# A change to a kernel

A Trainium2 kernel in Tile. Each change is traced through the code before it is run; then its result is given, and at the end why.

## The inputs

From the reference program:

~~~python
kernel_name = 'mk_recurrent_d1_jaxref_r4_1ce301'
~~~

The reference program's inputs, by name, type and shape:

~~~text
L0_attn_x: float32 [2, 2048, 256]
L0_attn_W_qkv: float32 [768, 256]
L0_attn_W_proj: float32 [256, 256]
L0_attn_b_proj: float32 [256]
L0_attn_ln_gamma: float32 [256]
L0_attn_ln_beta: float32 [256]
L0_attn_spatial_centers: float32 [256, 2]
L0_ffn_wqkv: float32 [2, 256, 1536]
L0_ffn_q_scale: float32 [2, 64]
L0_ffn_k_scale: float32 [2, 64]
L0_ffn_wo: float32 [2, 512, 256]
L0_ffn_ln_g: float32 [2, 256]
L0_ffn_ln_b: float32 [2, 256]
L0_ffn_w1: float32 [2, 256, 1364]
L0_ffn_b1: float32 [2, 1364]
L0_ffn_w2: float32 [2, 682, 256]
L0_ffn_b2: float32 [2, 256]
~~~

## The kernel

This version passes the check below. Parts that the changes do not touch are left out, as marked.

~~~python
from contextlib import ExitStack
import numpy as np
import concourse.bass as bass
import concourse.tile as tile
from concourse import mybir
from concourse._compat import with_exitstack
from concourse.bass_isa import ReduceOp
from concourse.masks import make_identity
F32 = mybir.dt.float32
AF = mybir.ActivationFunctionType
ALU = mybir.AluOpType
AX = mybir.AxisListType
PSUM = bass.MemoryType.PSUM
B, N, D = 2, 2048, 256
P = 128
NT = N // P
CH = 512
NCH = N // CH
TPC = CH // P
EPS = 1e-5
NG, GH, HD, HP = 4, 4, 16, 32
NC_SP = 256
DEPTH, H2, HD2, INNER = 2, 8, 64, 512
HID = 682
NM = (HID + P - 1) // P
MASKED = -1e30
@with_exitstack
def gated_recurrent_kernel(ctx: ExitStack, tc: tile.TileContext, t: dict, out: bass.AP):
    nc = tc.nc
    xf = t["x"].rearrange("b n d -> (b n) d")
    x_ch = xf.rearrange("(c t p) d -> c p t d", t=TPC, p=P)
    out_ch = out.rearrange("b n d -> (b n) d").rearrange("(c t p) d -> c p t d", t=TPC, p=P)
    const = ctx.enter_context(tc.tile_pool(name="const", bufs=1))
    ident = const.tile([P, P], F32, name="ident")
    make_identity(nc, ident)
    eps_t = const.tile([P, 1], F32, name="eps_t")
    nc.gpsimd.memset(eps_t, EPS)
    mean_w = const.tile([P, P], F32, name="mean_w")
    nc.gpsimd.memset(mean_w, 1.0 / D)
    vecs = const.tile([P, DEPTH, 2 * NM + 6], F32, name="vecs")
    nc.scalar.dma_start(vecs, t["vecs"])
    b2_row = const.tile([P, D], F32, name="b2_row")
    nc.scalar.dma_start(b2_row, t["b2"][DEPTH - 1 : DEPTH, :].to_broadcast([P, D]))
    xA = [const.tile([P, 2, N + 1], F32, name=f"xA{b}") for b in range(B)]
    for b in range(B):
        nc.gpsimd.memset(xA[b][:, :, 0:1], 0.0)
    dram = ctx.enter_context(tc.tile_pool(name="dram", bufs=1, space=bass.MemoryType.DRAM))
    s_out = [dram.tile([P, TPC, D], F32, name=f"s_out{c}") for c in range(B * NCH)]
    with tc.tile_pool(name="s", bufs=1) as sp:
        s_all = sp.tile([P, B * NT, D], F32, name="s_all")
        norms(tc, t, xA, s_all, ident, eps_t, x_ch)
        global_attention(tc, t, xA, s_all, s_out, ident)
    ffn_branch(tc, t, xA, s_out, ident, eps_t, mean_w, vecs, b2_row, x_ch, out_ch)
def norms(tc, t, xA, s_all, ident, eps_t, x_ch):
    nc = tc.nc
    with tc.tile_pool(name="ln", bufs=2) as lp, tc.tile_pool(name="ln1", bufs=1) as lp1, tc.tile_pool(
        name="ln_ps", bufs=4, space=PSUM
    ) as lps:
        gam = lp1.tile([P, D], F32, name="gam")
        nc.scalar.dma_start(gam, t["ln_gamma"][None, :].to_broadcast([P, D]))
        bet = lp1.tile([P, D], F32, name="bet")
        nc.scalar.dma_start(bet, t["ln_beta"][None, :].to_broadcast([P, D]))
        bpr = lp1.tile([P, D], F32, name="bpr")
        nc.scalar.dma_start(bpr, t["b_proj"][None, :].to_broadcast([P, D]))
        nc.vector.tensor_add(bet, bet, bpr)
        def stats(src, c, tag):
            mv = lp.tile([P, TPC, 2], F32, tag=f"mv{tag}", name=f"mv{tag}_{c}")
            for i in range(TPC):
                st = lp.tile([P, 6], F32, tag=f"st{tag}", name=f"st{tag}_{c}_{i}", bufs=4)
                nc.vector.bn_stats(st, src[:, i, :])
                nc.vector.bn_aggr(mv[:, i, :], st)
            rs = lp.tile([P, TPC], F32, tag=f"rs{tag}", name=f"rs{tag}_{c}")
            nc.scalar.activation(rs, mv[:, :, 1], AF.Sqrt, bias=eps_t)
            nc.vector.reciprocal(rs, rs)
            return mv, rs
        for c in range(B * NCH):
            b, cc = divmod(c, NCH)
            xt = lp.tile([P, TPC, D], F32, tag="xt", name=f"xt_{c}", bufs=3)
            nc.sync.dma_start(xt, x_ch[c])
            mv, rs = stats(xt, c, "a")
            xn = lp.tile([P, TPC, D], F32, tag="xn", name=f"xn_{c}")
            for i in range(TPC):
                nc.vector.tensor_scalar(
                    xn[:, i, :], xt[:, i, :], mv[:, i, 0:1], rs[:, i : i + 1], ALU.subtract, ALU.mult
                )
            for k in range(2):
                pt = lps.tile([P, CH], F32, tag="pt", name=f"pt_{c}_{k}")
                for i in range(TPC):
                    nc.tensor.transpose(pt[:, i * P : (i + 1) * P], xn[:, i, k * P : (k + 1) * P], ident)
                nc.scalar.copy(xA[b][:, k, 1 + cc * CH : 1 + (cc + 1) * CH], pt)
            mv, rs = stats(xn, c, "b")
            sl = s_all[:, c * TPC : (c + 1) * TPC, :]
            for i in range(TPC):
                nc.vector.tensor_scalar(
                    sl[:, i, :], xn[:, i, :], mv[:, i, 0:1], rs[:, i : i + 1], ALU.subtract, ALU.mult
                )
            nc.gpsimd.tensor_mul(sl, sl, gam[:, None, :].to_broadcast([P, TPC, D]))
            nc.gpsimd.tensor_add(sl, sl, bet[:, None, :].to_broadcast([P, TPC, D]))
def spatial_bias(tc, t, pool):
    nc = tc.nc
    bias = pool.tile([P, 2, NC_SP], F32, name="bias")
    bias_last = pool.tile([1, NC_SP], F32, name="bias_last")
    with tc.tile_pool(name="sb", bufs=1) as sp:
        cb = sp.tile([P, NC_SP, 2], F32, name="cb")
        nc.sync.dma_start(
            cb.rearrange("p n c -> p (n c)"),
            t["centers"].rearrange("n c -> (n c)")[None, :].to_broadcast([P, 2 * NC_SP]),
        )
        cp = sp.tile([P, 3, 2], F32, name="cp")
        nc.gpsimd.memset(cp, 0.0)
        nc.sync.dma_start(cp[1:P, 0, :], t["centers"][0 : P - 1, :])
        nc.sync.dma_start(cp[:, 1, :], t["centers"][P - 1 : 2 * P - 1, :])
        nc.sync.dma_start(cp[0:1, 2, :], t["centers"][2 * P - 1 : 2 * P, :])
        dy = sp.tile([P, NC_SP], F32, name="dy")
        for kt in range(3):
            rows = P if kt < 2 else 1
            d = bias[:, kt, :] if kt < 2 else bias_last
            nc.vector.tensor_scalar(d, cb[:rows, :, 0], cp[:rows, kt, 0:1], None, ALU.subtract)
            nc.vector.tensor_mul(d, d, d)
            nc.vector.tensor_scalar(dy[:rows], cb[:rows, :, 1], cp[:rows, kt, 1:2], None, ALU.subtract)
            nc.vector.tensor_mul(dy[:rows], dy[:rows], dy[:rows])
            nc.vector.tensor_add(d, d, dy[:rows])
            nc.scalar.activation(d, d, AF.Sqrt)
        nc.vector.memset(bias[0:1, 0, :], 0.0)
        mx = sp.tile([P, 1], F32, name="mx")
        nc.vector.tensor_reduce(mx, bias.rearrange("p k n -> p (k n)"), AX.X, ALU.max)
        mx1 = sp.tile([1, 1], F32, name="mx1")
        nc.vector.tensor_reduce(mx1, bias_last, AX.X, ALU.max)
        nc.vector.tensor_max(mx[0:1], mx[0:1], mx1)
        mxa = sp.tile([P, 1], F32, name="mxa")
        nc.gpsimd.partition_all_reduce(mxa, mx, P, ReduceOp.max)
        on = sp.tile([P, 1], F32, name="on")
        nc.vector.tensor_scalar(on, mxa, 1e-6, -0.1, ALU.is_gt, ALU.mult)
        co = sp.tile([P, 1], F32, name="co")
        nc.vector.tensor_scalar_max(co, mxa, 1e-6)
        nc.vector.reciprocal(co, co)
        nc.vector.tensor_mul(co, co, on)
        nc.vector.tensor_scalar_mul(bias, bias, co)
        nc.vector.tensor_scalar_mul(bias_last, bias_last, co[0:1])
    return bias, bias_last
PATTERN = (
    "S0 S3 P1 P2 S0 P3 V V P2 P0 S3 S1 P1 P0 S3 S2 P1 S0 S2 P3 X P3 P0 S1 S2 X S1 P0 P2 S3 S1 S0 P2 P3 V V P1 S2"
).split()
SPAN = 4
LEAD = 4
LAG = 2
NB = 4
def global_attention(tc, t, xA, s_all, s_out, ident):
    nc = tc.nc
    with ExitStack() as ctx:
        cp = ctx.enter_context(tc.tile_pool(name="ga_c", bufs=1))
        bias, bias_last = spatial_bias(tc, t, cp)
        p2 = ctx.enter_context(tc.tile_pool(name="ga_2", bufs=2))
        psr = ctx.enter_context(tc.tile_pool(name="ps_r", bufs=1, space=PSUM))
        w = {}
        for n in ("wq", "wk", "wv"):
            w[n] = cp.tile([P, 2, NG * P], F32, name=n)
            nc.scalar.dma_start(w[n], t[n])
        wp = cp.tile([P, NG, D], F32, name="wp")
        nc.scalar.dma_start(wp, t["wp"])
        ones = cp.tile([P, 2 * P + 1], F32, name="ones")
        nc.scalar.dma_start(ones, t["ones"])
        ones_row, ones_col = ones[:, P : 2 * P], ones[:, 2 * P :]
        negm = [cp.tile([P, TPC * GH, HP], F32, name=f"negm{i}") for i in range(2)]
        for m in negm:
            nc.gpsimd.memset(m, 0.0)
        ctx.enter_context(tc.manual_schedule())
        units = [(b, g, qc) for b in range(B) for g in range(NG) for qc in range(NCH)]
        groups = [(b, g) for b in range(B) for g in range(NG)]
        turn = {"s": 0, "p": 0}
        def bank(name, shape=(P, CH), ring="s"):
            turn[ring] += 1
            return psr.tile(list(shape), F32, tag=f"{ring}{turn[ring] % NB}", name=name)
        qkv = {}
        def open_group(gi):
            b, g = groups[gi]
            qkv[gi] = (
                p2.tile([P, N], F32, tag="qT", name=f"qT_{b}_{g}"),
                p2.tile([P, N], F32, tag="kT", name=f"kT_{b}_{g}"),
                p2.tile([P, NT, P], F32, tag="v", name=f"v_{b}_{g}"),
            )
        def prep_qk(gi, n, c):
            b, g = groups[gi]
            dst = qkv[gi][0 if n == "wq" else 1][:, c * CH : (c + 1) * CH]
            ps = bank(f"pp_{b}_{g}_{c}_{n}")
            for k in range(2):
                nc.tensor.matmul(
                    ps, w[n][:, k, g * P : (g + 1) * P], xA[b][:, k, 1 + c * CH : 1 + (c + 1) * CH],
                    start=(k == 0), stop=(k == 1),
                )
            if n == "wq":
                nc.scalar.activation(dst, ps, AF.Copy, scale=HD ** -0.5)
            else:
                nc.scalar.activation(dst, ps, AF.Identity, bias=ones_col)
        def prep_v(gi, c):
            b, g = groups[gi]
            ps = bank(f"pv_{b}_{g}_{c}", (P, TPC, P))
            for i in range(TPC):
                at = 1 + c * CH + i * P
                for k in range(2):
                    nc.tensor.matmul(
                        ps[:, i, :], xA[b][:, k, at : at + P], w["wv"][:, k, g * P : (g + 1) * P],
                        start=(k == 0), stop=(k == 1),
                    )
            nc.vector.tensor_add(
                qkv[gi][2][:, c * TPC : (c + 1) * TPC, :], ps, ones_row[:, None, :].to_broadcast([P, TPC, P])
            )
        def prep_pieces(gi):
            return (
                [lambda: open_group(gi)]
                + [(lambda c=c: prep_qk(gi, "wk", c)) for c in range(NCH)]
                + [(lambda c=c: prep_qk(gi, "wq", c)) for c in range(NCH)]
                + [(lambda c=c: prep_v(gi, c)) for c in range(NCH)]
            )
        mxs, qas = {}, {}
        taken = [0] * GH
        def max_piece(j):
            n, at = divmod(taken[j], TPC * NCH)
            if n >= len(units):
                return
            taken[j] += 1
            i, c = divmod(at, NCH)
            b, g, qc = units[n]
            qT, kT, _ = qkv[b * NG + g]
            if n not in mxs:
                mxs[n] = p2.tile([P, TPC * GH, NCH], F32, tag="mx", name=f"mx_{n}")
            rows = slice(j * HP, (j + 1) * HP)
            ps = bank(f"pm_{n}_{i}_{c}_{j}", ring="p")
            q0 = qc * CH + i * P
            nc.tensor.matmul(
                ps, qT[rows, q0 : q0 + P], kT[rows, c * CH : (c + 1) * CH], start=True, stop=True
            )
            nc.vector.tensor_reduce(mxs[n][:, i * GH + j, c : c + 1], ps, AX.X, ALU.max)
            if all(x >= (n + 1) * TPC * NCH for x in taken):
                nc.vector.tensor_reduce(negm[n % 2][:, :, HD : HD + 1], mxs[n], AX.X, ALU.max, negate=True)
                others.insert(0, lambda: augment(n))
        def augment(n):
            b, g, qc = units[n]
            nm = negm[n % 2]
            ps = bank(f"pn_{n}")
            for i in range(TPC):
                nc.tensor.transpose(
                    ps[:, i * P : (i + 1) * P],
                    nm[:, i * GH : (i + 1) * GH, :].rearrange("p j d -> p (j d)"),
                    ident,
                )
            qas[n] = p2.tile([P, CH], F32, tag="qa", name=f"qa_{n}")
            nc.vector.tensor_add(qas[n], qkv[b * NG + g][0][:, qc * CH : (qc + 1) * CH], ps)
        es = {}
        scored = [0] * GH
        summed = [0]
        pos, os = {}, {}
        def score_piece(j):
            n, kt = divmod(scored[j], NT)
            if n >= len(units):
                return
            scored[j] += 1
            b, g, qc = units[n]
            kT = qkv[b * NG + g][1]
            rows = slice(j * HP, (j + 1) * HP)
            ps = bank(f"ps_{n}_{kt}_{j}")
            nc.tensor.matmul(ps, kT[rows, kt * P : (kt + 1) * P], qas[n][rows, :], start=True, stop=True)
            if qc == 0 and kt < 3:
                bt = bias[:, kt, :] if kt < 2 else bias_last
                m = bt.shape[0]
                nc.vector.tensor_add(ps[:m, 1 : 1 + NC_SP], ps[:m, 1 : 1 + NC_SP], bt)
            e = p2.tile([P, CH], F32, tag="e", name=f"e_{n}_{kt}_{j}", bufs=20)
            nc.scalar.activation(e, ps, AF.Exp)
            es[n, kt, j] = e
        def sum_piece():
            n, kt = divmod(summed[0] - LAG, NT)
            summed[0] += 1
            if n < 0 or n >= len(units):
                return
            b, g, qc = units[n]
            v = qkv[b * NG + g][2]
            if kt % 2 == 0:
                pos[n] = bank(f"po_{n}_{kt}", ring="p")
            for j in range(GH):
                nc.tensor.matmul(
                    pos[n][j * HP : (j + 1) * HP, :], v[:, kt, j * HP : (j + 1) * HP], es.pop((n, kt, j)),
                    start=(kt % 2 == 0), stop=(kt % 2 == 1),
                )
            if kt == 1:
                os[n] = p2.tile([P, CH], F32, tag="o", name=f"o_{n}")
                nc.scalar.copy(os[n], pos.pop(n))
            elif kt % 2 == 1:
                part = p2.tile([P, CH], F32, tag="part", name=f"part_{n}_{kt}", bufs=3)
                nc.scalar.copy(part, pos.pop(n))
                nc.gpsimd.tensor_add(os[n], os[n], part)
            if kt == NT - 1:
                after.append(lambda: others.insert(0, lambda: sums(n, os.pop(n))))
        def sums(n, o):
            ps = bank(f"pd_{n}", (P, TPC, P))
            for i in range(TPC):
                nc.tensor.transpose(ps[:, i, :], o[:, i * P : (i + 1) * P], ident)
            rd = p2.tile([P, TPC, GH, 1], F32, tag="rd", name=f"rd_{n}")
            nc.vector.reciprocal(
                rd, ps.rearrange("p i (j d) -> p i j d", d=HP)[:, :, :, HD : HD + 1]
            )
            rb = p2.tile([P, TPC, GH, HP], F32, tag="rb", name=f"rb_{n}", bufs=1)
            nc.gpsimd.tensor_copy(rb, rd.to_broadcast([P, TPC, GH, HP]))
            others.insert(0, lambda: normalize(n, o, rb))
        def normalize(n, o, rb):
            ps = bank(f"pr_{n}")
            for i in range(TPC):
                nc.tensor.transpose(
                    ps[:, i * P : (i + 1) * P], rb[:, i].rearrange("p j d -> p (j d)"), ident
                )
            nc.vector.tensor_mul(o, o, ps)
            others[:0] = [lambda: project(n, o, 0), lambda: project(n, o, 2)]
        def project(n, o, i):
            b, g, qc = units[n]
            ps = bank(f"px_{n}_{i}", (P, 2, D))
            for ii in range(2):
                nc.tensor.matmul(
                    ps[:, ii, :], o[:, (i + ii) * P : (i + ii + 1) * P], wp[:, g, :], start=True, stop=True
                )
            at = b * NT + qc * TPC + i
            nc.vector.tensor_add(s_all[:, at : at + 2, :], s_all[:, at : at + 2, :], ps)
            if g == NG - 1 and i:
                nc.sync.dma_start(s_out[b * NCH + qc], s_all[:, at - 2 : at + 2, :])
        others, after = [], []
        for f in prep_pieces(0):
            f()
        for _ in range(TPC * NCH + LEAD):
            for j in range(GH):
                max_piece(j)
        while others:
            others.pop(0)()
        periods = len(units) * NT // SPAN + 1
        prep_from = {}
        for n, (b, g, qc) in enumerate(units):
            gi = b * NG + g
            if qc == 0 and gi + 1 < len(groups):
                prep_from[n * NT // SPAN + 1] = gi + 1
        prep = []
        for at in range(periods + 1):
            if at in prep_from:
                prep = prep_pieces(prep_from[at])
                prep.pop(0)()
            for f in after:
                f()
            after.clear()
            for op in PATTERN:
                if op[0] == "P":
                    max_piece(int(op[1]))
                elif op[0] == "S":
                    score_piece(int(op[1]))
                elif op == "V":
                    sum_piece()
                elif others:
                    others.pop(0)()
                elif prep:
                    prep.pop(0)()
        for f in after:
            f()
        while others:
            others.pop(0)()
def ffn_branch(tc, t, xA, s_out, ident, eps_t, mean_w, vecs, b2_row, x_ch, out_ch):
    nc = tc.nc
    with ExitStack() as ctx:
        cp = ctx.enter_context(tc.tile_pool(name="ff_c", bufs=1))
        pool = ctx.enter_context(tc.tile_pool(name="ff", bufs=2))
        psr = ctx.enter_context(tc.tile_pool(name="ps_f", bufs=1, space=PSUM))
        mask = cp.tile([P, 2 * P], F32, name="mask")
        nc.gpsimd.memset(mask, 0.0)
        nc.gpsimd.affine_select(
            out=mask[:, :P], in_=mask[:, :P], compare_op=ALU.is_ge, fill=MASKED, base=0,
            pattern=[[1, P]], channel_multiplier=-1,
        )
        nc.gpsimd.affine_select(
            out=mask[:, P:], in_=mask[:, P:], compare_op=ALU.is_ge, fill=MASKED, base=0,
            pattern=[[-1, P]], channel_multiplier=1,
        )
        mhalf = cp.tile([P, H2], F32, name="mhalf")
        nc.gpsimd.memset(mhalf, -0.5)
        ctx.enter_context(tc.manual_schedule())
        turn = [0]
        def bank(name, shape=(P, CH)):
            turn[0] += 1
            return psr.tile(list(shape), F32, tag=f"f{turn[0] % 8}", name=name)
        later = []
        def soon(n, f):
            later.append([n, f])
        def piece(f):
            f()
            for x in later:
                x[0] -= 1
            due = [x for x in later if x[0] < 0]
            later[:] = [x for x in later if x[0] >= 0]
            for _, g in due:
                g()
        W = {}
        def load_scales(l):
            sc = cp.tile([P, 2, 2, HD2], F32, tag="sc", name=f"sc_{l}")
            hf = HD2 // 2
            for i, n in enumerate(("q_scale", "k_scale")):
                row = t[n][l : l + 1, :]
                nc.sync.dma_start(sc[:, 0, i, :], row.to_broadcast([P, HD2]))
                nc.sync.dma_start(sc[:, 1, i, :hf], row[:, hf:].to_broadcast([P, hf]))
                nc.sync.dma_start(sc[:, 1, i, hf:], row[:, :hf].to_broadcast([P, hf]))
            W["sc"] = sc
        def load_tables(l, cc):
            for i in range(2):
                x = cp.tile([P, TPC, 2, HD2], F32, tag=f"rt{i}_{cc}", name=f"rt{i}_{l}_{cc}")
                nc.sync.dma_start(x, t["rot"][:, i, cc * TPC : (cc + 1) * TPC])
                xr = x.rearrange("p t q d -> p t (q d)")
                nc.gpsimd.tensor_mul(
                    xr, xr,
                    W["sc"][:, i].rearrange("p q d -> p (q d)")[:, None, :].to_broadcast([P, TPC, 2 * HD2]),
                )
                W["rt", i, cc] = x
        def load_qkv(l):
            W["qkv"] = cp.tile([P, 2, 3 * INNER], F32, tag="wqkv", name=f"wqkv_{l}")
            for k in range(2):
                nc.sync.dma_start(W["qkv"][:, k, :], t["wqkv"][l, k * P : (k + 1) * P, :])
        def load_o(l):
            W["o"] = cp.tile([P, INNER // P, D], F32, tag="wo", name=f"wo_{l}")
            nc.sync.dma_start(W["o"], t["wo"][l].rearrange("(c p) n -> p c n", p=P))
        def load_1(l):
            W["1"] = cp.tile([P, 2, 2 * HID], F32, tag="w1", name=f"w1_{l}")
            for k in range(2):
                nc.sync.dma_start(W["1"][:, k, :], t["w1"][l, k * P : (k + 1) * P, :])
        def load_2(l):
            W["2"] = cp.tile([P, NM, D], F32, tag="w2", name=f"w2_{l}")
            full = HID // P
            nc.sync.dma_start(
                W["2"][:, :full, :], t["w2"][l, : full * P, :].rearrange("(m p) n -> p m n", p=P)
            )
            nc.sync.dma_start(W["2"][: HID - full * P, full, :], t["w2"][l, full * P :, :])
        held = {}
        def residual(kind, b, cc, k, ps, col):
            at = 1 + cc * CH
            n = CH if k == 0 or cc == NCH - 1 else CH - 1
            x = xA[b][:, k, at : at + CH]
            if n < CH:
                h = pool.tile([P, 1], F32, tag=f"held{kind}{b}", name=f"held{kind}_{b}_{cc}")
                nc.vector.scalar_tensor_tensor(h, ps[:, n:], col, x[:, n:], ALU.add, ALU.add)
                held[kind, b] = (cc, h)
            nc.vector.scalar_tensor_tensor(x[:, :n], ps[:, :n], col, x[:, :n], ALU.add, ALU.add)
        def release(kind, b):
            if (kind, b) in held:
                cc, h = held.pop((kind, b))
                at = (cc + 1) * CH
                nc.vector.tensor_copy(xA[b][:, 1, at : at + 1], h)
        slots = [(l, b, cc) for l in range(DEPTH) for cc in range(NCH) for b in range(B)]
        st = {}
        kvs = {}
        oTs = {}
        def a_project(s, i, n):
            l, b, cc = slots[s]
            nm = f"{s}_{i}_{n}"
            ti = cc * TPC + i
            ps = bank(f"pp_{nm}")
            for k in range(2):
                at = ti * P + (1 if k == 0 else 0)
                nc.tensor.matmul(
                    ps, xA[b][:, k, at : at + P], W["qkv"][:, k, n * INNER : (n + 1) * INNER],
                    start=(k == 0), stop=(k == 1),
                )
            if n == 2:
                v = pool.tile([P, INNER], F32, tag=f"v{b}", name=f"v_{nm}", bufs=3)
                nc.scalar.copy(v, ps)
                kvs[l, b, ti, "v"] = v
                if i == 0:
                    soon(0, lambda: release("a", b))
                return
            if n == 0:
                st[s, i] = {"ss": pool.tile([P, 2, H2], F32, tag="ss", name=f"ss_{nm}"), "rot": []}
            S = st[s, i]
            sq = pool.tile([P, INNER], F32, tag="sqq", name=f"sqq_{nm}")
            nc.scalar.activation(sq, ps, AF.Square)
            rot = pool.tile([P, H2, HD2], F32, tag=f"rot{n}", name=f"rot_{nm}")
            swp = pool.tile([P, H2, HD2], F32, tag="swp", name=f"swp_{nm}")
            src = ps.rearrange("p (h d) -> p h d", d=HD2)
            hf = HD2 // 2
            tcs, tsn = (W["rt", x, cc][:, i, n, None, :] for x in range(2))
            nc.vector.tensor_mul(rot, src, tcs.to_broadcast([P, H2, HD2]))
            nc.vector.tensor_mul(swp[..., :hf], src[..., hf:], tsn[..., :hf].to_broadcast([P, H2, hf]))
            nc.vector.tensor_mul(swp[..., hf:], src[..., :hf], tsn[..., hf:].to_broadcast([P, H2, hf]))
            nc.gpsimd.tensor_add(rot, rot, swp)
            S["rot"].append(rot)
            def norm():
                nc.vector.tensor_reduce(
                    S["ss"][:, n, :], sq.rearrange("p (h d) -> p h d", d=HD2), AX.X, ALU.add
                )
                rn = pool.tile([P, H2], F32, tag="rn", name=f"rn_{nm}")
                nc.vector.tensor_scalar_max(rn, S["ss"][:, n, :], 1e-24)
                nc.gpsimd.tensor_tensor(rn, rn, mhalf, ALU.pow)
                nc.gpsimd.tensor_mul(rot, rot, rn[:, :, None].to_broadcast([P, H2, HD2]))
            soon(1, norm)
        def a_turn(s, i, n):
            l, b, cc = slots[s]
            ti = cc * TPC + i
            nm = f"{s}_{i}_{n}"
            rf = st[s, i]["rot"][n].rearrange("p h d -> p (h d)")
            ps = bank(f"pt_{nm}", (P, 4, P))
            for c in range(4):
                nc.tensor.transpose(ps[:, c, :], rf[:, c * P : (c + 1) * P], ident)
            x = pool.tile([P, 4, P], F32, tag="qT" if n == 0 else f"kT{b}", name=f"xT_{nm}")
            if n == 0:
                nc.scalar.copy(x, ps)
                st[s, i]["qT"] = x
            else:
                nc.vector.tensor_copy(x, ps)
                kvs[l, b, ti, "k"] = x
        def parts_of(s, i):
            l, b, cc = slots[s]
            ti = cc * TPC + i
            return [(pa, ti - 1 + pa) for pa in range(2) if ti - 1 + pa >= 0]
        def a_scores(s, i, hb):
            l, b, cc = slots[s]
            S = st[s, i]
            parts = parts_of(s, i)
            lo = parts[0][0] * P
            pss = [bank(f"ps_{s}_{i}_{hb}_{r}", (P, 2, 2 * P)) for r in range(2)]
            for x in range(2):
                for pa, kt in parts:
                    for r in range(2):
                        rows = slice(r * HD2, (r + 1) * HD2)
                        nc.tensor.matmul(
                            pss[r][:, x, pa * P : (pa + 1) * P], S["qT"][rows, 2 * hb + x, :],
                            kvs[l, b, kt, "k"][rows, 2 * hb + x, :], start=True, stop=True,
                        )
            if hb == 0:
                S["mx"] = pool.tile([P, 2, 2, 2], F32, tag="wmx", name=f"wmx_{s}_{i}")
                S["ls"] = pool.tile([P, 2, 2, 2], F32, tag="wls", name=f"wls_{s}_{i}")
                S["sm"] = {}
            mx, ls = S["mx"], S["ls"]
            for r in range(2):
                sm = pool.tile([P, 2, 2 * P], F32, tag="sm", name=f"sm_{s}_{i}_{hb}_{r}", bufs=6)
                S["sm"][hb, r] = sm
                for x in range(2):
                    nc.vector.tensor_tensor_reduce(
                        sm[:, x, lo:], pss[r][:, x, lo:], mask[:, lo:], -1.0, 3e38, ALU.add, ALU.min,
                        mx[:, hb, r, x : x + 1],
                    )
            def weights():
                for r in range(2):
                    sm = S["sm"][hb, r]
                    for x in range(2):
                        nc.scalar.activation(
                            sm[:, x, lo:], sm[:, x, lo:], AF.Exp, scale=-1.0,
                            bias=mx[:, hb, r, x : x + 1], accum_out=ls[:, hb, r, x : x + 1],
                        )
            def normalize():
                nc.vector.reciprocal(ls[:, hb], ls[:, hb])
                for r in range(2):
                    sm = S["sm"][hb, r][:, :, lo:]
                    nc.gpsimd.tensor_mul(sm, sm, ls[:, hb, r, :, None].to_broadcast([P, 2, 2 * P - lo]))
            soon(0, weights)
            soon(1, normalize)
        def a_weights(s, i, hb):
            S = st[s, i]
            parts = parts_of(s, i)
            p0 = parts[0][0]
            for r in range(2):
                ps = bank(f"pw_{s}_{i}_{hb}_{r}", (P, 2, 2, P))
                for x in range(2):
                    for pa, _ in parts:
                        nc.tensor.transpose(
                            ps[:, x, pa, :], S["sm"][hb, r][:, x, pa * P : (pa + 1) * P], ident
                        )
                pT = pool.tile([P, 2, 2, P], F32, tag="pT", name=f"pT_{s}_{i}_{hb}_{r}", bufs=4)
                if r == 0:
                    nc.scalar.copy(pT[:, :, p0:, :], ps[:, :, p0:, :])
                else:
                    nc.vector.tensor_copy(pT[:, :, p0:, :], ps[:, :, p0:, :])
                S["pT", hb, r] = pT
        def a_sums(s, i, hb):
            l, b, cc = slots[s]
            S = st[s, i]
            parts = parts_of(s, i)
            if hb == 0:
                S["po"] = bank(f"po_{s}_{i}", (P, 4, P))
            for x in range(2):
                c = 2 * hb + x
                for pa, kt in parts:
                    for r in range(2):
                        h = 2 * c + r
                        nc.tensor.matmul(
                            S["po"][r * HD2 : (r + 1) * HD2, c, :],
                            kvs[l, b, kt, "v"][:, h * HD2 : (h + 1) * HD2], S["pT", hb, r][:, x, pa, :],
                            start=(pa == parts[0][0]), stop=(pa == 1),
                        )
            if hb == 1:
                if i == 0:
                    oTs[s] = pool.tile([P, INNER // P, CH], F32, tag="oT", name=f"oT_{s}", bufs=1)
                nc.scalar.copy(oTs[s][:, :, i * P : (i + 1) * P], S["po"])
                del st[s, i]
        def a_out(s, k):
            l, b, cc = slots[s]
            ps = bank(f"px_{s}_{k}")
            for c in range(INNER // P):
                nc.tensor.matmul(
                    ps, W["o"][:, c, k * P : (k + 1) * P], oTs[s][:, c, :],
                    start=(c == 0), stop=(c == INNER // P - 1),
                )
            residual("a", b, cc, k, ps, 0.0)
        fs = {}
        def f_mean(s):
# ... lines 603 to 607 left out
            hc = pool.tile([P, 2, CH], F32, tag="hc", name=f"hc_{s}")
# ... lines 609 to 611 left out
            sq = pool.tile([P, 2, CH], F32, tag="sq", name=f"sq_{s}", bufs=1)
            fs[s] = {"hc": hc, "sq": sq, "u": []}
            soon(0, lambda: nc.scalar.activation(sq, hc, AF.Square))
        def f_var(s):
# ... lines 616 to 620 left out
            rs = pool.tile([P, CH], F32, tag="rs", name=f"rs_{s}", bufs=1)
            def scale():
                nc.scalar.activation(rs, pw, AF.Sqrt, bias=eps_t)
                nc.vector.reciprocal(rs, rs)
                V = vecs[:, l, :]
                for k in range(2):
                    c0 = 2 * NM + k
                    nc.vector.tensor_mul(hc[:, k, :], hc[:, k, :], rs)
                    nc.vector.tensor_scalar(
                        hc[:, k, :], hc[:, k, :], V[:, c0 : c0 + 1], V[:, c0 + 2 : c0 + 3], ALU.mult, ALU.add
                    )
            gates.append(scale)
        def f_gate(s, m, n):
            l, b, cc = slots[s]
            nm = f"{s}_{m}_{n}"
            V = vecs[:, l, :]
# ... lines 637 to 644 left out
            if n == 1:
                gl = pool.tile([P, CH], F32, tag="gl", name=f"gl_{nm}")
                nc.scalar.activation(gl[:mw], ps[:mw], AF.Gelu, bias=V[:mw, NM + m : NM + m + 1])
                fs[s]["gl"] = gl
            else:
                u = pool.tile([P, CH], F32, tag="u", name=f"u_{nm}", bufs=9)
# ... lines 651 to 654 left out
        def f_out(s, k, part):
            l, b, cc = slots[s]
            F = fs[s]
            V = vecs[:, l, :]
# ... lines 659 to 671 left out
            if part == 0:
                F["py"] = bank(f"pz_{s}_{k}", (P, 2, D))
                F["s"] = pool.tile([P, 2, D], F32, tag="s", name=f"s_{s}_{k}")
                F["x"] = pool.tile([P, 2, D], F32, tag="x", name=f"x_{s}_{k}")
                F["y"] = pool.tile([P, 2, D], F32, tag="y", name=f"y_{s}_{k}")
# ... lines 677 to 692 left out
                nc.vector.tensor_add(y, F["py"], b2_row[:, None, :].to_broadcast([P, 2, D]))
                def gate():
                    nc.scalar.activation(y, y, AF.Silu)
                    nc.gpsimd.tensor_mul(y, y, ys)
                    nc.gpsimd.tensor_add(y, y, yx)
                    nc.sync.dma_start(out_ch[b * NCH + cc][:, 2 * k : 2 * k + 2, :], y)
# ... lines 699 to 704 left out
        for cc in range(1, NCH):
# ... lines 706 to 735 left out
                def run(q, n=1):
                    for _ in range(n):
                        if q:
                            piece(q.pop(0))
# ... lines 740 to 774 left out
def _padded_heads(w):
    wt = np.zeros((D, NG * GH, HP), w.dtype)
    wt[:, :, :HD] = w.T.reshape(D, NG * GH, HD)
    return np.ascontiguousarray(wt.reshape(2, P, NG * P).transpose(1, 0, 2))
# ... lines 779 to 792 left out
def _ones():
    one = np.zeros((P, 2 * P + 1), np.float32)
    rows = np.arange(P)
    mark = rows % HP == HD
    one[:, :P] = mark[:, None] & (rows[:, None] // HP == rows[None, :] // HP)
    one[:, P : 2 * P] = mark[None, :]
    one[:, 2 * P] = mark
    return one
# ... lines 801 to 834 left out
def kernel(**inputs):
# ... lines 836 to 839 left out
    for name, a in _layout(inputs).items():
        arrays[f"in_{name}_dram"] = a
        args[name] = nc.dram_tensor(
            f"in_{name}_dram", a.shape, mybir.dt.from_np(a.dtype), kind="ExternalInput"
        ).ap()
    out = nc.dram_tensor("out_0_dram", (B, N, D), F32, kind="ExternalOutput").ap()
# ... lines 846 to 850 left out
~~~

## The check

Each version is built for the chip and then run in the instruction-level simulator with its race detector on. The run must end, and the outputs must be finite and agree with the reference within bounds. A version can fail by a data race, a semaphore race, a deadlock, NaN or inf, wrong values, a read of memory that it has not written, or a refusal by the build. The simulator fills memory that was never written with NaN and refuses most reads of bytes that still belong to an earlier tile. Tile gives a tile its slot at its first write; tiles of one tag take their slots in the order in which the code first writes them, while other ready work may be reordered; a deadlock over slots is found when the kernel is built. The race detector takes semaphore waits and drains, with what follows from them, as order. Queue order serves between TensorE's matmuls and transposes, except in the row-tile case below; on another engine it does not order a compute instruction's write after an earlier compute instruction's read, whatever the distance. It also counts as data races, when nothing orders them, two engines on one PSUM bank and 32-partition quadrant, reads included; two matmuls from different row tiles of one tiling mode into one bank and quadrant; and two Pool instructions in which different Q7 cores both read or both write the same 16 partitions, the cores being counted from each operand's start partition. A wait on an engine's compute instruction covers its earlier compute instructions. Most reads of SBUF or PSUM bytes last written under another tensor's name are refused, padding included.

## Change 1, to the kernel above

~~~diff
--- before.py
+++ after.py
@@ -48,108 +48,60 @@
     s_out = [dram.tile([P, TPC, D], F32, name=f"s_out{c}") for c in range(B * NCH)]
     with tc.tile_pool(name="s", bufs=1) as sp:
         s_all = sp.tile([P, B * NT, D], F32, name="s_all")
-        norms(tc, t, xA, s_all, ident, eps_t, x_ch)
-        global_attention(tc, t, xA, s_all, s_out, ident)
+        global_attention(tc, t, xA, s_all, s_out, ident, eps_t, x_ch)
     ffn_branch(tc, t, xA, s_out, ident, eps_t, mean_w, vecs, b2_row, x_ch, out_ch)
-def norms(tc, t, xA, s_all, ident, eps_t, x_ch):
-    nc = tc.nc
-    with tc.tile_pool(name="ln", bufs=2) as lp, tc.tile_pool(name="ln1", bufs=1) as lp1, tc.tile_pool(
-        name="ln_ps", bufs=4, space=PSUM
-    ) as lps:
-        gam = lp1.tile([P, D], F32, name="gam")
-        nc.scalar.dma_start(gam, t["ln_gamma"][None, :].to_broadcast([P, D]))
-        bet = lp1.tile([P, D], F32, name="bet")
-        nc.scalar.dma_start(bet, t["ln_beta"][None, :].to_broadcast([P, D]))
-        bpr = lp1.tile([P, D], F32, name="bpr")
-        nc.scalar.dma_start(bpr, t["b_proj"][None, :].to_broadcast([P, D]))
-        nc.vector.tensor_add(bet, bet, bpr)
-        def stats(src, c, tag):
-            mv = lp.tile([P, TPC, 2], F32, tag=f"mv{tag}", name=f"mv{tag}_{c}")
-            for i in range(TPC):
-                st = lp.tile([P, 6], F32, tag=f"st{tag}", name=f"st{tag}_{c}_{i}", bufs=4)
-                nc.vector.bn_stats(st, src[:, i, :])
-                nc.vector.bn_aggr(mv[:, i, :], st)
-            rs = lp.tile([P, TPC], F32, tag=f"rs{tag}", name=f"rs{tag}_{c}")
-            nc.scalar.activation(rs, mv[:, :, 1], AF.Sqrt, bias=eps_t)
-            nc.vector.reciprocal(rs, rs)
-            return mv, rs
-        for c in range(B * NCH):
-            b, cc = divmod(c, NCH)
-            xt = lp.tile([P, TPC, D], F32, tag="xt", name=f"xt_{c}", bufs=3)
-            nc.sync.dma_start(xt, x_ch[c])
-            mv, rs = stats(xt, c, "a")
-            xn = lp.tile([P, TPC, D], F32, tag="xn", name=f"xn_{c}")
-            for i in range(TPC):
-                nc.vector.tensor_scalar(
-                    xn[:, i, :], xt[:, i, :], mv[:, i, 0:1], rs[:, i : i + 1], ALU.subtract, ALU.mult
-                )
-            for k in range(2):
-                pt = lps.tile([P, CH], F32, tag="pt", name=f"pt_{c}_{k}")
-                for i in range(TPC):
-                    nc.tensor.transpose(pt[:, i * P : (i + 1) * P], xn[:, i, k * P : (k + 1) * P], ident)
-                nc.scalar.copy(xA[b][:, k, 1 + cc * CH : 1 + (cc + 1) * CH], pt)
-            mv, rs = stats(xn, c, "b")
-            sl = s_all[:, c * TPC : (c + 1) * TPC, :]
-            for i in range(TPC):
-                nc.vector.tensor_scalar(
-                    sl[:, i, :], xn[:, i, :], mv[:, i, 0:1], rs[:, i : i + 1], ALU.subtract, ALU.mult
-                )
-            nc.gpsimd.tensor_mul(sl, sl, gam[:, None, :].to_broadcast([P, TPC, D]))
-            nc.gpsimd.tensor_add(sl, sl, bet[:, None, :].to_broadcast([P, TPC, D]))
-def spatial_bias(tc, t, pool):
+def spatial_bias(tc, t, pool, tmp, **how):
     nc = tc.nc
     bias = pool.tile([P, 2, NC_SP], F32, name="bias")
     bias_last = pool.tile([1, NC_SP], F32, name="bias_last")
-    with tc.tile_pool(name="sb", bufs=1) as sp:
-        cb = sp.tile([P, NC_SP, 2], F32, name="cb")
-        nc.sync.dma_start(
-            cb.rearrange("p n c -> p (n c)"),
-            t["centers"].rearrange("n c -> (n c)")[None, :].to_broadcast([P, 2 * NC_SP]),
-        )
-        cp = sp.tile([P, 3, 2], F32, name="cp")
-        nc.gpsimd.memset(cp, 0.0)
-        nc.sync.dma_start(cp[1:P, 0, :], t["centers"][0 : P - 1, :])
-        nc.sync.dma_start(cp[:, 1, :], t["centers"][P - 1 : 2 * P - 1, :])
-        nc.sync.dma_start(cp[0:1, 2, :], t["centers"][2 * P - 1 : 2 * P, :])
-        dy = sp.tile([P, NC_SP], F32, name="dy")
-        for kt in range(3):
-            rows = P if kt < 2 else 1
-            d = bias[:, kt, :] if kt < 2 else bias_last
-            nc.vector.tensor_scalar(d, cb[:rows, :, 0], cp[:rows, kt, 0:1], None, ALU.subtract)
-            nc.vector.tensor_mul(d, d, d)
-            nc.vector.tensor_scalar(dy[:rows], cb[:rows, :, 1], cp[:rows, kt, 1:2], None, ALU.subtract)
-            nc.vector.tensor_mul(dy[:rows], dy[:rows], dy[:rows])
-            nc.vector.tensor_add(d, d, dy[:rows])
-            nc.scalar.activation(d, d, AF.Sqrt)
-        nc.vector.memset(bias[0:1, 0, :], 0.0)
-        mx = sp.tile([P, 1], F32, name="mx")
-        nc.vector.tensor_reduce(mx, bias.rearrange("p k n -> p (k n)"), AX.X, ALU.max)
-        mx1 = sp.tile([1, 1], F32, name="mx1")
-        nc.vector.tensor_reduce(mx1, bias_last, AX.X, ALU.max)
-        nc.vector.tensor_max(mx[0:1], mx[0:1], mx1)
-        mxa = sp.tile([P, 1], F32, name="mxa")
-        nc.gpsimd.partition_all_reduce(mxa, mx, P, ReduceOp.max)
-        on = sp.tile([P, 1], F32, name="on")
-        nc.vector.tensor_scalar(on, mxa, 1e-6, -0.1, ALU.is_gt, ALU.mult)
-        co = sp.tile([P, 1], F32, name="co")
-        nc.vector.tensor_scalar_max(co, mxa, 1e-6)
-        nc.vector.reciprocal(co, co)
-        nc.vector.tensor_mul(co, co, on)
-        nc.vector.tensor_scalar_mul(bias, bias, co)
-        nc.vector.tensor_scalar_mul(bias_last, bias_last, co[0:1])
+    cb = tmp.tile([P, NC_SP, 2], F32, name="cb", **how)
+    nc.sync.dma_start(
+        cb.rearrange("p n c -> p (n c)"),
+        t["centers"].rearrange("n c -> (n c)")[None, :].to_broadcast([P, 2 * NC_SP]),
+    )
+    cp = pool.tile([P, 3, 2], F32, name="cp")
+    nc.gpsimd.memset(cp, 0.0)
+    nc.sync.dma_start(cp[1:P, 0, :], t["centers"][0 : P - 1, :])
+    nc.sync.dma_start(cp[:, 1, :], t["centers"][P - 1 : 2 * P - 1, :])
+    nc.sync.dma_start(cp[0:1, 2, :], t["centers"][2 * P - 1 : 2 * P, :])
+    dy = tmp.tile([P, NC_SP], F32, name="dy", **how)
+    for kt in range(3):
+        rows = P if kt < 2 else 1
+        d = bias[:, kt, :] if kt < 2 else bias_last
+        nc.vector.tensor_scalar(d, cb[:rows, :, 0], cp[:rows, kt, 0:1], None, ALU.subtract)
+        nc.vector.tensor_mul(d, d, d)
+        nc.vector.tensor_scalar(dy[:rows], cb[:rows, :, 1], cp[:rows, kt, 1:2], None, ALU.subtract)
+        nc.vector.tensor_mul(dy[:rows], dy[:rows], dy[:rows])
+        nc.vector.tensor_add(d, d, dy[:rows])
+        nc.scalar.activation(d, d, AF.Sqrt)
+    nc.vector.memset(bias[0:1, 0, :], 0.0)
+    mx = pool.tile([P, 1], F32, name="mx")
+    nc.vector.tensor_reduce(mx, bias.rearrange("p k n -> p (k n)"), AX.X, ALU.max)
+    mx1 = pool.tile([1, 1], F32, name="mx1")
+    nc.vector.tensor_reduce(mx1, bias_last, AX.X, ALU.max)
+    nc.vector.tensor_max(mx[0:1], mx[0:1], mx1)
+    mxa = pool.tile([P, 1], F32, name="mxa")
+    nc.gpsimd.partition_all_reduce(mxa, mx, P, ReduceOp.max)
+    on = pool.tile([P, 1], F32, name="on")
+    nc.vector.tensor_scalar(on, mxa, 1e-6, -0.1, ALU.is_gt, ALU.mult)
+    co = pool.tile([P, 1], F32, name="co")
+    nc.vector.tensor_scalar_max(co, mxa, 1e-6)
+    nc.vector.reciprocal(co, co)
+    nc.vector.tensor_mul(co, co, on)
+    nc.vector.tensor_scalar_mul(bias, bias, co)
+    nc.vector.tensor_scalar_mul(bias_last, bias_last, co[0:1])
     return bias, bias_last
 PATTERN = (
-    "S0 S3 P1 P2 S0 P3 V V P2 P0 S3 S1 P1 P0 S3 S2 P1 S0 S2 P3 X P3 P0 S1 S2 X S1 P0 P2 S3 S1 S0 P2 P3 V V P1 S2"
+    "S0 S3 P1 P2 S0 P3 V V N P2 P0 S3 S1 P1 P0 S3 S2 P1 S0 S2 P3 X N P3 P0 S1 S2 X S1 P0 P2 S3 S1 S0 P2 P3 V V N P1 S2"
 ).split()
 SPAN = 4
 LEAD = 4
 LAG = 2
 NB = 4
-def global_attention(tc, t, xA, s_all, s_out, ident):
+def global_attention(tc, t, xA, s_all, s_out, ident, eps_t, x_ch):
     nc = tc.nc
     with ExitStack() as ctx:
         cp = ctx.enter_context(tc.tile_pool(name="ga_c", bufs=1))
-        bias, bias_last = spatial_bias(tc, t, cp)
         p2 = ctx.enter_context(tc.tile_pool(name="ga_2", bufs=2))
         psr = ctx.enter_context(tc.tile_pool(name="ps_r", bufs=1, space=PSUM))
         w = {}
@@ -164,6 +116,16 @@
         negm = [cp.tile([P, TPC * GH, HP], F32, name=f"negm{i}") for i in range(2)]
         for m in negm:
             nc.gpsimd.memset(m, 0.0)
+        gam = cp.tile([P, D], F32, name="gam")
+        nc.scalar.dma_start(gam, t["ln_gamma"][None, :].to_broadcast([P, D]))
+        bet = cp.tile([P, D], F32, name="bet")
+        nc.scalar.dma_start(bet, t["ln_beta"][None, :].to_broadcast([P, D]))
+        bpr = cp.tile([P, D], F32, name="bpr")
+        nc.scalar.dma_start(bpr, t["b_proj"][None, :].to_broadcast([P, D]))
+        ep4 = cp.tile([P, TPC], F32, name="ep4")
+        nc.gpsimd.memset(ep4, EPS)
+        mhalf = cp.tile([P, TPC], F32, name="mh4")
+        nc.gpsimd.memset(mhalf, -0.5)
         ctx.enter_context(tc.manual_schedule())
         units = [(b, g, qc) for b in range(B) for g in range(NG) for qc in range(NCH)]
         groups = [(b, g) for b in range(B) for g in range(NG)]
@@ -171,6 +133,59 @@
         def bank(name, shape=(P, CH), ring="s"):
             turn[ring] += 1
             return psr.tile(list(shape), F32, tag=f"{ring}{turn[ring] % NB}", name=name)
+        def stats(src, mv, tiles):
+            for i in tiles:
+                st = p2.tile([P, 6], F32, tag="st", name="st", bufs=4)
+                nc.vector.bn_stats(st, src[:, i, :])
+                nc.vector.bn_aggr(mv[:, i, :], st)
+        def inv_std(mv, rs):
+            nc.gpsimd.tensor_add(rs, mv[:, :, 1], ep4)
+            nc.gpsimd.tensor_tensor(rs, rs, mhalf, ALU.pow)
+        def xn_pieces(c):
+            b, cc = divmod(c, NCH)
+            sl = s_all[:, c * TPC : (c + 1) * TPC, :]
+            h = {}
+            def load():
+                h["x"] = p2.tile([P, TPC, D], F32, tag="xt", name=f"xt_{c}", bufs=2)
+                nc.sync.dma_start(h["x"], x_ch[c])
+                h["mv"] = p2.tile([P, TPC, 2], F32, tag="mv", name=f"mv_{c}", bufs=2)
+                h["rs"] = p2.tile([P, TPC], F32, tag="rs", name=f"rs_{c}", bufs=2)
+            def root():
+                if b:
+                    inv_std(h["mv"], h["rs"])
+                else:
+                    nc.scalar.activation(h["rs"], h["mv"][:, :, 1], AF.Sqrt, bias=eps_t)
+                    nc.vector.reciprocal(h["rs"], h["rs"])
+            def apply(tiles):
+                for i in tiles:
+                    nc.vector.tensor_scalar(
+                        sl[:, i, :], h["x"][:, i, :], h["mv"][:, i, 0:1], h["rs"][:, i : i + 1],
+                        ALU.subtract, ALU.mult,
+                    )
+            def turn_over(k):
+                pt = bank(f"pt_{c}_{k}")
+                for i in range(TPC):
+                    nc.tensor.transpose(pt[:, i * P : (i + 1) * P], sl[:, i, k * P : (k + 1) * P], ident)
+                nc.scalar.copy(xA[b][:, k, 1 + cc * CH : 1 + (cc + 1) * CH], pt)
+            return [
+                load, lambda: stats(h["x"], h["mv"], (0, 1)), lambda: stats(h["x"], h["mv"], (2, 3)), root,
+                lambda: apply((0, 1)), lambda: apply((2, 3)),
+            ], [lambda: turn_over(0), lambda: turn_over(1)]
+        def s_pieces(c):
+            sl = s_all[:, c * TPC : (c + 1) * TPC, :]
+            h = {}
+            def first():
+                h["mv"] = p2.tile([P, TPC, 2], F32, tag="mvs", name=f"mvs_{c}", bufs=2)
+                h["rs"] = p2.tile([P, TPC], F32, tag="rss", name=f"rss_{c}", bufs=2)
+                stats(sl, h["mv"], (0, 1))
+            def rest():
+                stats(sl, h["mv"], (2, 3))
+                inv_std(h["mv"], h["rs"])
+            def apply(i):
+                x = sl[:, i, :]
+                nc.vector.scalar_tensor_tensor(x, x, h["mv"][:, i, 0:1], gam, ALU.subtract, ALU.mult)
+                nc.vector.scalar_tensor_tensor(x, x, h["rs"][:, i : i + 1], bet, ALU.mult, ALU.add)
+            return [first, rest] + [(lambda i=i: apply(i)) for i in range(TPC)]
         qkv = {}
         def open_group(gi):
             b, g = groups[gi]
@@ -321,8 +336,27 @@
             if g == NG - 1 and i:
                 nc.sync.dma_start(s_out[b * NCH + qc], s_all[:, at - 2 : at + 2, :])
         others, after = [], []
-        for f in prep_pieces(0):
-            f()
+        open_group(0)
+        firsts = [xn_pieces(c) for c in range(NCH)]
+        for c in range(2):
+            firsts[c][0].pop(0)()
+        for c in range(NCH + 1):
+            if c < NCH:
+                if c + 2 < NCH:
+                    firsts[c + 2][0].pop(0)()
+                for f in firsts[c][0] + firsts[c][1]:
+                    f()
+            if c:
+                prep_qk(0, "wk", c - 1)
+                prep_qk(0, "wq", c - 1)
+                prep_v(0, c - 1)
+        nc.vector.tensor_add(bet, bet, bpr)
+        bias, bias_last = spatial_bias(tc, t, cp, p2, tag="e", bufs=20)
+        aside = [f for c in range(NCH) for f in s_pieces(c)]
+        for c in range(NCH, 2 * NCH):
+            own, turns = xn_pieces(c)
+            aside += own + [lambda q=turns: others.extend(q)]
+        aside += [f for c in range(NCH, 2 * NCH) for f in s_pieces(c)]
         for _ in range(TPC * NCH + LEAD):
             for j in range(GH):
                 max_piece(j)
@@ -349,6 +383,9 @@
                     score_piece(int(op[1]))
                 elif op == "V":
                     sum_piece()
+                elif op == "N":
+                    if aside:
+                        aside.pop(0)()
                 elif others:
                     others.pop(0)()
                 elif prep:
~~~

### Trace

1. The diff, hunk by hunk.
- Main body: `norms(...)` goes; `global_attention` takes `eps_t, x_ch`.
- `norms` and its pools `ln`, `ln1`, `ln_ps` are removed.
- `spatial_bias`: the pool `sb` goes; `cb` and `dy` take tag `e` of `p2`, and the small tiles go to `ga_c`.
- `PATTERN`: three `N` tokens are added.
- `global_attention` constants: `gam`, `bet`, `bpr`, `ep4`, `mh4` are added.
- New helpers `stats`, `inv_std`, `xn_pieces`, `s_pieces` use tags `xt, mv, rs, st, mvs, rss`, `s`-ring banks, `s_all` and `xA`.
- Prologue: batch 0 is normalised and projected chunk by chunk; the list `aside` is built for the rest.
- Main loop: `N` pops `aside`; `aside` may extend `others`.

2. SBUF space, in bytes per partition, with 32-byte padding.
- const: 512 + 32 + 512 + 160 + 1024 + 2·16416 = 35072.
- `s_all`: 32768.
- `ga_c`: weights 12288, `wp` 4096, `ones` 1056, `negm` 4096, three rows 3072, `ep4` and `mh4` 64, bias tiles 3072, `cp` and five scalars 192, which is 27936.
- `ga_2`: q/k/v 49152, `mx` 512, `qa` 4096, `e` 40960, `o` 4096, `part` 6144, `rd` 128, `rb` 2048, `xt` 8192, small tags 384, which is 115712.
- The total is 211488. The Trainium skill's SBUF page gives about 208 KiB usable, 212992. It fits by about 1,300. `cb` is 2048 bytes and `dy` 1024, so tag `e` does not grow.

3. PSUM: `turn_over` uses `bank(...)` on ring `s`, so there are still 8 tags of one bank. Its four transposes write a bank that `nc.scalar.copy` empties at once, so no bank of that ring is held open across others. `ln_ps` is gone with its readers.

4. Operand legality. `inv_std` runs on Pool with SBUF operands of shape [128, 4]; `mv[:, :, 1]` is strided, which is allowed. `ALU.pow` on Pool takes `mhalf` as a full tensor. `scalar_tensor_tensor` takes a `[P,1]` scalar and two SBUF inputs, all starting at partition 0, so the different-quadrant hang does not arise. `bias` is assigned in `global_attention` before the first `score_piece` call, so the closure finds it.

5. Is the batch 0 prologue in order? For c=0 to 3 the pieces are load (two ahead), stats, root, apply, then both turn-overs, and `prep_qk(0, …, c-1)` and `prep_v(0, c-1)` come one trip later. Trip c=4 prepares chunk 3. All 12 prep pieces of group 0 are written, and `xt` with two buffers holds: load c+2 follows chunk c-1's last reader but precedes chunk c's apply. With two slots, load(2) on trip 0 is written before the readers of `xt_0` are written in code. Could that deadlock? The load is a DMA on the sync queue; it waits for `xt_0`'s slot, whose readers run on Vector and on that queue need only load(0). Loads 0 and 1 precede it on that queue, and nothing that chunk 0 needs follows it there. The wait is met; no cycle closes.

6. Does `s_pieces(c)` for batch 0 come before `project` adds to the same `s_all` tiles? Three `N` a period: chunk 0's six pieces go in periods 0 and 1, chunk 3's by period 7. Project of unit 0 falls in period 6 (next step), of unit 3 in period 18. This closes.

7. How many `X` slots are there, and who uses them? The pattern has 2 `X`, 4 `V`, and 4 of each `P0..P3`.
- Max: after the prologue `taken` is 20 each, then +4 a period, the last token being `P1` after both `X`. Unit n completes when 20 + 4(at+1) = 16(n+1), so at = 4n−2, and `augment(n)` takes the first `X` of period 4n−1.
- Sums: kt=15 of unit n is `V` call 16n+17, in period 4n+4. At the start of 4n+5 `sums` enters the front of `others`. The `X` slots of 4n+5 go to `sums` and `normalize`, those of 4n+6 to the two `project` calls.
- So from period 5 on, each four periods give 8 slots, 5 used by these, 3 left over.

8. Prep of group 1 starts at `prep_from[0*16//4+1]`, period 1. `prep_pieces(1)` has 13 entries; `prep.pop(0)()` takes `open_group`, leaving 12: four `wk`, four `wq`, four `v`. They run only at `elif prep`, when `others` is empty.
- Period 1: 2 pieces (2 done). Period 2: 2 (4).
- Period 3: `augment(1)`, then 1 (5). Period 4: 2 (7).
- Periods 5, 6: unit 0's four pieces; none.
- Period 7: `augment(2)`, then 1 (8). Period 8: 2 (10).
- Periods 9, 10: unit 1's four; none.

Without the new turn-overs, periods 11 and 12 would finish pieces 11 and 12.

9. Where do the turn-overs of batch 1 land? `aside` holds 24 entries for `s_pieces(0..3)`, then 7 per chunk: six own and the `others.extend(q)`. The extends sit at indices 30, 37, 44 and 51. With three pops a period they run in period 10 (first `N`), 12 (second `N`, which lies between the two `X`), 14 (third `N`), 17 (first `N`).
- Period 11: first `X` `augment(3)`, second `X` chunk 4's first turn-over.
- Period 12: first `X` chunk 4's second; then chunk 5's pair is queued; second `X` takes chunk 5's first.
- Periods 13, 14: unit 2's `sums`, `normalize`, two `project`; chunk 6's pair is queued behind.
- Period 15: `augment(4)`, then chunk 5's second.
- Period 16: both of chunk 6.

`others` is never empty at an `X` between periods 11 and 16, so `prep` does not move: 10 of 12 are done.

10. Is the remainder kept? At period 17 (unit 4, 4·16//4+1) the code runs `prep = prep_pieces(prep_from[at])`, which replaces the list. The two entries left, `prep_v(1, 2)` and `prep_v(1, 3)`, are dropped. Nothing else calls `prep_v` for group 1. Hence `v_0_1[:, 8:16, :]` is never written.

11. Who reads it? Unit 4 is group 1, qc 0. `sum_piece` reaches n=4, kt=8 at call 4·16+8+2 = 74, period 18: `nc.tensor.matmul(pos[n]…, v[:, kt, …], …)` with kt=8. `v_0_1` is the second tile of tag `v`, so the slot has had no earlier `v` tile in it, and its upper half holds nothing that was written under that name. Of group 1's q/k/v tiles, scores and maxima of unit 4 use only qT and kT, whose eight pieces were among the ten, so no earlier read fails there.

12. Remaining places. In group 2's window, periods 17 to 32 have exactly 12 spare slots for 12 pieces, and chunk 7's two turn-overs, queued in period 17, take two of them; the same loss would recur. Chunk 4's turn-overs (periods 11, 12) precede its in-place `s_pieces` apply at index 54, period 18; this closes. `prep` for group 4 starts in period 49, well after all of `xA[1]` is written.

13. Weighing: space is tight but fits, and no unordered access was found. The dropped `v` pieces follow from Python list counts and hold on every schedule. The forecast is a read of never-written memory in `v_0_1`, at unit 4's kt=8; NaN would be only its consequence.

Verdict before the run: it reads memory that it has not written, or goes out of bounds (chance of passing: 4 in 100).

### Result

The version read memory that it had not written, or went out of bounds.

~~~text
RuntimeError: Attempt to read data for sbuf tensor v_0_1_785 (id: 95) accessed memory that's uninitialized
~~~

## Trying a fix

Step 10 found this: v_0_1 in the message is group 1's v tile, whose prep_v(1, 2) and prep_v(1, 3) are discarded. The suffix 785 and id 95 are the message's own. Moving turn-overs from X to N restores prep's slots in every window.

~~~diff
--- before.py
+++ after.py
@@ -356,5 +356,5 @@
         for c in range(NCH, 2 * NCH):
             own, turns = xn_pieces(c)
-            aside += own + [lambda q=turns: others.extend(q)]
+            aside += own + turns
         aside += [f for c in range(NCH, 2 * NCH) for f in s_pieces(c)]
         for _ in range(TPC * NCH + LEAD):
~~~

Group 1 again finishes 12 pieces by period 12. Group 2 has six by period 24, so its first wq precedes unit 8's maxima in period 27, which merely flushing leftovers would miss. `aside` grows to 80 entries: turn-overs end in period 18, batch 1's `s_pieces` in period 26, before group 4's prep in 49 and unit 16's projection in 70. No tile is added. The remaining risk is an unseen ordering fault later. Chance of passing: 88 in 100.

The patched version passed the check.

The run confirms that the fault is gone and that no other failure shows in the simulator; the patched version was not run on a chip. The patch cures the fault. Its price is four more `aside` entries, so batch 1's `s_pieces` end in period 26 instead of 25. `prep = prep_pieces(prep_from[at])` still discards any remainder silently and could be guarded. That flushing alone would fail was counted, not run.

## Why change 1 failed

A piece left in a list that is overwritten never runs, so its bytes are never written. The rule comes from the Python code, and the message bears it out. Before the change, nothing else used the `X` slots that `sums`, `normalize`, `project` and `augment` left: 16 for prep's 12 pieces in group 1's window, exactly 12 in group 2's. By the code a chip would sum whatever bytes lay in half of V (not run).

The trace in hindsight. The forecast before the first run was right. Steps 8 to 10 decided it, and a recount gives the same extends (indices 30, 37, 44, 51) and the same read at call 74, period 18. Step 12 foresaw a loss in group 2 but missed an earlier harm there: by the count, only the four `wk` pieces would run before period 27, when unit 8's maxima first read qT. No run reached that read in the failing version. The patched version's pass shows that the tiles of step 2, which the patch leaves unchanged, fit, and settles step 5's early load into `xt`, as far as the simulator goes. No deciding step rested on left-out lines.

To carry over. When a change adds work to a queue that is served ahead of another in a fixed slot pattern, count the slots left before the lower queue is replaced, and check that every piece that writes a later-read tile still runs, and runs before that read.
